# A change to a kernel

A Trainium2 kernel in Tile for eight cores. Each change is traced through the code before it is run; then its result is given, and at the end why.

## The inputs

From the reference program:

~~~python
kernel_name = 'mk_xattn_ffn_d1_seqx_r4_37f202'
~~~

The reference program's inputs, by name, type and shape, before any split over the cores:

~~~text
x: bfloat16 [8, 112, 256]
ctx_1024: bfloat16 [8, 375, 256]
L0_ffn_gate_w: bfloat16 [256, 8]
L0_ffn_w1: bfloat16 [8, 256, 1024]
L0_ffn_b1: bfloat16 [8, 1024]
L0_ffn_w2: bfloat16 [8, 1024, 256]
L0_ffn_b2: bfloat16 [8, 256]
~~~

## The kernel

This version passes the check below.

~~~python
from concourse import mybir
from concourse.replica_groups import CoreAddress, get_dma_mask_from_physical, logical_to_physical_core_id
F32 = mybir.dt.float32
F16 = mybir.dt.float16
BF = mybir.dt.bfloat16
U32 = mybir.dt.uint32
I32 = mybir.dt.int32
ACTF = mybir.ActivationFunctionType
OP = mybir.AluOpType
AX = mybir.AxisListType
T, D, V, E, FF = 112, 256, 375, 8, 1024
NB, JB = 3, 16
CAP = NB * JB
NB2 = 4
H = D // 2
VP, VJ = 125, 3
G = E + 1
EPS = 1e-5
NARM = 512
ALL8 = ("core_a", "core_b", "hbm")
def input_shard_spec():
    return {
        "x": (ALL8, None, None),
        "ctx_1024": (ALL8, None, None),
        "L0_ffn_w1": (ALL8, None, None),
        "L0_ffn_b1": (ALL8, None),
        "L0_ffn_w2": (ALL8, None, None),
    }
def peer_masks(chip, node):
    phys = [logical_to_physical_core_id(8 * chip + r, node) for r in range(8)]
    return [get_dma_mask_from_physical(phys[r], phys[0]) for r in range(1, 8)]
def kernel(tc, ins, outs):
    nc = tc.nc
    x_in, ctx_in = ins["x"], ins["ctx_1024"]
    gw_in = ins["L0_ffn_gate_w"]
    w1_in, b1_in, w2_in, b2_in = (ins["L0_ffn_" + n] for n in ("w1", "b1", "w2", "b2"))
    out = outs[0]
    pe, dve, act, pool = nc.tensor, nc.vector, nc.scalar, nc.gpsimd
    with (
        tc.sbuf_pool(name="sb", bufs=1) as sb,
        tc.psum_pool(name="psH", bufs=3) as psH,
        tc.psum_pool(name="psY", bufs=3) as psY,
        tc.psum_pool(name="psC", bufs=1) as psC,
    ):
        recv = [sb.tile([128, E, CAP + 2 * k], BF, name=f"recv{k}") for k in range(2)]
        recv2 = sb.tile([128, E, 2, NB2, JB], BF, name="recv2")
        yr2 = sb.tile([128, NB2, D], BF, name="yrb")
        every2 = sb.tile([T, E, D], BF, name="every2")
        yr = sb.tile([128, NB - 1, D], BF, name="yr")
        yl = [sb.tile([128, H], BF, name=f"yl{h}") for h in range(2)]
        near = sb.tile([T, 3, D], BF, name="near")
        far = [sb.tile([T, 2, D], BF, name=f"far{i}") for i in range(2)]
        shared = [t[:] for t in (*recv, yr, *yl)] + [near[:], *(t[:] for t in far), recv2[:], yr2[:], every2[:]]
        def dummies(n, ps=psY, cols=512):
            d_ps = ps.tile([128, 512], F32, name="d_ps", tag="y" if ps is psY else "h")
            for _ in range(n):
                pe.matmul(d_ps[:, :cols], lhsT=zeros[:, :128], rhs=zeros[:, :cols], start=True, stop=True)
        with (
            tc.collective(replica_groups=[list(range(8))], shared_outs=shared, sems=NB + 8) as cc,
            tc.manual_schedule(),
        ):
            zeros = sb.tile([128, 512], BF, name="zeros")
            dve.memset(zeros[:], 0.0)
            x_sb = sb.tile([T, D], BF, name="x_sb")
            nc.sync.dma_start(out=x_sb[:], in_=x_in[0])
            ctx = sb.tile([VP, VJ, D], BF, name="ctx")
            nc.scalar.dma_start(out=ctx[:], in_=ctx_in[0].rearrange("(p j) d -> p j d", j=VJ))
            gw = sb.tile([128, 2, E], BF, name="gw")
            nc.sync.dma_start(out=gw[:], in_=gw_in[:, :].rearrange("(k p) e -> p k e", p=128))
            b1r = sb.tile([8, 128], BF, name="b1r")
            nc.sync.dma_start(out=b1r[:], in_=b1_in[0].rearrange("(c p) -> c p", p=128))
            b2a = sb.tile([E, D], BF, name="b2a")
            nc.sync.dma_start(out=b2a[:], in_=b2_in[:, :])
            w1 = sb.tile([128, 2, FF], BF, name="w1")
            for k in range(2):
                for h in range(2):
                    fs = slice(h * FF // 2, (h + 1) * FF // 2)
                    nc.sync.dma_start(out=w1[:, k, fs], in_=w1_in[0, k * 128:(k + 1) * 128, fs])
            w2 = sb.tile([128, 8, D], BF, name="w2")
            for lo, hi in ((0, 2), (2, 5), (5, 8)):
                nc.sync.dma_start(out=w2[:, lo:hi, :],
                                  in_=w2_in[0, lo * 128:hi * 128, :].rearrange("(c p) d -> p c d", p=128))
            act.preload_act_table_set("natural_log_exp_and_others")
            avg = sb.tile([128, 128], BF, name="avg")
            dve.memset(avg[:], 1.0 / D)
            ident = sb.tile([128, 128], BF, name="ident")
            pool.memset(ident[:], 1.0)
            pool.affine_select(out=ident[:], in_=ident[:], compare_op=OP.is_equal, fill=0.0,
                               base=0, pattern=[[-1, 128]], channel_multiplier=1)
            identh = sb.tile([128, 128], F16, name="identh")
            dve.tensor_copy(out=identh[:], in_=ident[:])
            mhalf = sb.tile([T, 1], F32, name="mhalf")
            dve.memset(mhalf[:], -0.5)
            ones_h = sb.tile([1, 128], F16, name="ones_h")
            dve.memset(ones_h[:], 1.0)
            ones_t = sb.tile([T, 128], F16, name="ones_t")
            dve.memset(ones_t[:], 1.0)
            gg = sb.tile([128, 2, 2, G], F16, name="gg")
            dve.memset(gg[:, :, 0, E:G], 1.0 / D)
            dve.memset(gg[:, :, 1, E:G], 0.0)
            utri = sb.tile([T, T], F16, name="utri")
            pool.memset(utri[:], 1.0)
            pool.affine_select(out=utri[:], in_=utri[:], compare_op=OP.is_ge, fill=0.0,
                               base=0, pattern=[[1, T]], channel_multiplier=-1)
            iota_e = sb.tile([T, E], U32, name="iota_e")
            pool.iota(iota_e[:], pattern=[[1, E]], base=0, channel_multiplier=0)
            base_e = sb.tile([1, E], F16, name="base_e")
            pool.iota(base_e[:], pattern=[[128, E]], base=0, channel_multiplier=0,
                      allow_small_or_imprecise_dtypes=True)
            dummies(5)
            dummies(2, cols=128)
            st1 = sb.tile([T, 6], F32, name="st1")
            dve.bn_stats(out=st1[:], in_=x_sb[:])
            mv1 = sb.tile([T, 2], F32, name="mv1")
            dve.bn_aggr(out=mv1[:], in_=st1[:])
            xch = sb.tile([T, D], F16, name="xch")
            dve.tensor_scalar(out=xch[:], in0=x_sb[:], scalar1=mv1[:, 0:1], scalar2=None, op0=OP.subtract)
            xcl = sb.tile([T, D], F16, name="xcl")
            dve.scalar_tensor_tensor(out=xcl[:], in0=x_sb[:], scalar=mv1[:, 0:1], in1=xch[:],
                                     op0=OP.subtract, op1=OP.subtract)
            nmx1 = sb.tile([T, 1], F32, name="nmx1")
            rs1 = sb.tile([T, 1], F32, name="rs1")
            pool.tensor_scalar(out=rs1[:], in0=mv1[:, 1:2], scalar1=EPS, scalar2=None, op0=OP.add)
            pool.tensor_tensor(out=rs1[:], in0=rs1[:], in1=mhalf[:], op=OP.pow)
            nrs1 = sb.tile([T, 1], F32, name="nrs1")
            pool.tensor_scalar(out=nrs1[:], in0=rs1[:], scalar1=-1.0, scalar2=None, op0=OP.mult)
            pool.tensor_scalar(out=nmx1[:], in0=mv1[:, 0:1], scalar1=-1.0, scalar2=None, op0=OP.mult)
            iota_s = sb.tile([T, NB, E, JB], F16, name="iota_s")
            pool.iota(iota_s[:], pattern=[[JB, NB], [128, E], [1, JB]], base=1, channel_multiplier=0,
                      allow_small_or_imprecise_dtypes=True)
            ctxT = sb.tile([128, 2, VJ, VP], BF, name="ctxT")
            cps = [psH.tile([128, VJ, 128], BF, name="c_ps", tag="h") for _ in range(2)]
            xh_ps = psC.tile([128, 2, T], F16, name="xh_ps", tag="c0")
            for k in range(2):
                for j in range(VJ):
                    pe.transpose(cps[k][:, j, :VP], ctx[:, j, k * 128:(k + 1) * 128], ident[:VP, :VP])
                if k == 0:
                    for kk in range(2):
                        pe.transpose(xh_ps[:, kk, :], xch[:, kk * 128:(kk + 1) * 128], identh[:T, :T])
            gm_ps = psY.tile([128, E], F32, name="gm_ps", tag="y")
            for k in range(2):
                pe.matmul(gm_ps[:], lhsT=avg[:], rhs=gw[:, k, :], start=(k == 0), stop=(k == 1))
            xl_ps = psC.tile([128, 2, T], F16, name="xl_ps", tag="c1")
            for k in range(2):
                pe.transpose(xl_ps[:, k, :], xcl[:, k * 128:(k + 1) * 128], identh[:T, :T])
            act.copy(out=ctxT[:, 0, :, :], in_=cps[0][:, :, :VP])
            xhT = sb.tile([128, 2, T], F16, name="xhT")
            dve.tensor_copy(out=xhT[:], in_=xh_ps[:])
            dve.tensor_copy(out=ctxT[:, 1, :, :], in_=cps[1][:, :, :VP])
            xlT = sb.tile([128, 2, T], F16, name="xlT")
            act.copy(out=xlT[:], in_=xl_ps[:])
            s_ps = psH.tile([T, VJ, VP], F32, name="s_ps", tag="h")
            for n, (lhs, k) in enumerate(((xhT, 0), (xhT, 1), (xlT, 0), (xlT, 1))):
                for js in ([slice(0, 1), slice(1, 2), slice(2, 3)] if n == 2 else [slice(0, VJ)]):
                    pe.matmul(s_ps[:, js, :], lhsT=lhs[:, k, :], rhs=ctxT[:, k, js, :], start=(n == 0), stop=(n == 3))
            gc = sb.tile([128, 2, E], F32, name="gc")
            dve.tensor_tensor(out=gc[:], in0=gw[:], in1=gm_ps[:, None, :].broadcast_to([128, 2, E]), op=OP.subtract)
            dve.tensor_copy(out=gg[:, :, 0, :E], in_=gc[:])
            dve.tensor_tensor(out=gg[:, :, 1, :E], in0=gc[:], in1=gg[:, :, 0, :E], op=OP.subtract)
            cg_ps = psY.tile([VP, VJ, 2, G], F32, name="cg_ps", tag="y")
            for j in range(VJ):
                for k in range(2):
                    pe.matmul(cg_ps[:, j, :, :], lhsT=ctxT[:, k, j, :], rhs=gg[:, k, :, :], start=(k == 0), stop=(k == 1))
            xg_ps = psY.tile([T, 2, G], F32, name="xg_ps", tag="y")
            for k in range(2):
                pe.matmul(xg_ps[:], lhsT=xhT[:, k, :], rhs=gg[:, k, :, :], start=(k == 0), stop=False)
            for k in range(2):
                pe.matmul(xg_ps[:, 0, :], lhsT=xlT[:, k, :], rhs=gg[:, k, 0, :], start=False, stop=(k == 1))
            nmx = sb.tile([T, 1], F32, name="nmx")
            junk = sb.tile([T, VJ, VP], BF, name="junk")
            dve.tensor_scalar(out=junk[:], in0=s_ps[:], scalar1=nrs1[:], scalar2=3.0e38,
                              op0=OP.mult, op1=OP.min, accum_out=nmx[:])
            prob = sb.tile([T, VJ, VP], F16, name="prob")
            ssum = sb.tile([T, 1], F32, name="ssum")
            act.activation(out=prob[:], in_=s_ps[:], func=ACTF.Exp, bias=nmx[:], scale=rs1[:], accum_out=ssum[:])
            cg = sb.tile([VP, VJ, G], F32, name="cg")
            dve.tensor_reduce(out=cg[:], in_=cg_ps[:].rearrange("p j h g -> p j g h"), op=OP.add, axis=AX.X)
            cgs = sb.tile([VP, VJ, 2, G], F16, name="cgs")
            dve.tensor_copy(out=cgs[:, :, 0, :], in_=cg[:])
            dve.tensor_tensor(out=cgs[:, :, 1, :], in0=cg[:], in1=cgs[:, :, 0, :], op=OP.subtract)
            xl = sb.tile([T, G], F32, name="xl")
            dve.tensor_reduce(out=xl[:], in_=xg_ps[:].rearrange("p h g -> p g h"), op=OP.add, axis=AX.X)
            pT_ps = [psC.tile([VP, 2, T], F16, name="pT_ps0", tag="c0"), psH.tile([VP, 1, T], F16, name="pT_ps1", tag="h")]
            for j in range(VJ):
                pe.transpose(pT_ps[j // 2][:, j % 2, :], prob[:, j, :], identh[:T, :T])
            rsum = sb.tile([T, 1], F32, name="rsum")
            dve.reciprocal(out=rsum[:], in_=ssum[:])
            dgh = sb.tile([T, T], F16, name="dgh")
            dve.tensor_scalar(out=dgh[:], in0=identh[:T, :T], scalar1=ssum[:], scalar2=None, op0=OP.mult)
            pT = sb.tile([VP, VJ, T], F16, name="pT")
            dve.tensor_copy(out=pT[:, 0:2, :], in_=pT_ps[0][:])
            act.copy(out=pT[:, 2:3, :], in_=pT_ps[1][:])
            lp_ps = psC.tile([T, 2, G], F32, name="lp_ps", tag="c1")
            for j in range(VJ):
                pe.matmul(lp_ps[:], lhsT=pT[:, j, :], rhs=cgs[:, j, :, :], start=(j == 0), stop=(j == VJ - 1))
            u_ps = psY.tile([T, D], F32, name="u_ps", tag="y")
            pe.matmul(u_ps[:], lhsT=dgh[:], rhs=x_sb[:], start=True, stop=False)
            for j in range(VJ):
                pe.matmul(u_ps[:], lhsT=pT[:, j, :], rhs=ctx[:, j, :], start=False, stop=(j == VJ - 1))
            lp = sb.tile([T, G], F32, name="lp")
            dve.tensor_reduce(out=lp[:], in_=lp_ps[:].rearrange("p h g -> p g h"), op=OP.add, axis=AX.X)
            lg = sb.tile([T, G], F32, name="lg")
            dve.scalar_tensor_tensor(out=lg[:], in0=lp[:], scalar=rsum[:], in1=xl[:], op0=OP.mult, op1=OP.add)
            mx8 = sb.tile([T, 8], F32, name="mx8")
            dve.max(out=mx8[:], in_=lg[:, :E])
            nm2 = sb.tile([T, 1], F32, name="nm2")
            dve.scalar_tensor_tensor(out=nm2[:], in0=lg[:, E:G], scalar=-1.0, in1=nmx1[:], op0=OP.mult, op1=OP.add)
            d2 = sb.tile([T, 1], F32, name="d2")
            pool.tensor_scalar(out=d2[:], in0=lg[:, E:G], scalar1=lg[:, E:G], scalar2=-1.0, op0=OP.mult, op1=OP.mult)
            nd2 = sb.tile([T, 1], F32, name="nd2")
            pool.tensor_scalar(out=nd2[:], in0=d2[:], scalar1=EPS, scalar2=None, op0=OP.add)
            ix8 = sb.tile([T, 8], U32, name="ix8")
            dve.max_index(out=ix8[:], in_max=mx8[:], in_values=lg[:, :E])
            oneh = sb.tile([T, E], F16, name="oneh")
            dve.tensor_tensor(out=oneh[:], in0=iota_e[:], in1=ix8[:, 0:1].broadcast_to([T, E]), op=OP.is_equal)
            pos_ps = psC.tile([T, E], F32, name="pos_ps", tag="c0")
            pe.matmul(pos_ps[:], lhsT=ones_h[:, :T], rhs=base_e[:], start=True, stop=False)
            dummies(5, psH, 128)
            pe.matmul(pos_ps[:], lhsT=utri[:], rhs=oneh[:], start=False, stop=True)
            cnt_ps = psC.tile([128, E], F32, name="cnt_ps", tag="c1")
            pe.matmul(cnt_ps[:], lhsT=ones_t[:], rhs=oneh[:], start=True, stop=True)
            sq = sb.tile([T, D], F32, name="sq")
            vs2 = sb.tile([T, 1], F32, name="vs2")
            act.activation(out=sq[:], in_=u_ps[:], func=ACTF.Square, bias=nmx1[:], scale=rsum[:], accum_out=vs2[:])
            lnv = sb.tile([T, 1], F32, name="lnv")
            act.activation(out=lnv[:], in_=vs2[:], func=ACTF.Ln, bias=nd2[:], scale=1.0 / D)
            rs2 = sb.tile([T, 1], F32, name="rs2")
            act.activation(out=rs2[:], in_=lnv[:], func=ACTF.Exp, scale=-0.5)
            xc2 = sb.tile([T, D], F16, name="xc2")
            dve.tensor_scalar(out=xc2[:, :H], in0=u_ps[:, :H], scalar1=rsum[:], scalar2=nm2[:], op0=OP.mult, op1=OP.add)
            junk8 = sb.tile([T, E], F32, name="junk8")
            slot = sb.tile([T, 1], F32, name="slot")
            dve.tensor_tensor_reduce(out=junk8[:], in0=pos_ps[:], in1=oneh[:], scale=1.0, scalar=0.0,
                                     op0=OP.mult, op1=OP.add, accum_out=slot[:])
            act.activation(out=xc2[:, H:], in_=u_ps[:, H:], func=ACTF.Identity, bias=nm2[:], scale=rsum[:])
            nb = sb.tile([T, 1], F32, name="nb")
            pool.tensor_scalar(out=nb[:], in0=mx8[:, 0:1], scalar1=rs2[:], scalar2=-1.0, op0=OP.mult, op1=OP.mult)
            wsum = sb.tile([T, 1], F32, name="wsum")
            act.activation(out=junk8[:], in_=lg[:, :E], func=ACTF.Exp, bias=nb[:], scale=rs2[:], accum_out=wsum[:])
            P = sb.tile([T, NB, E, JB], F16, name="P")
            dve.tensor_scalar(out=P[:], in0=iota_s[:], scalar1=slot[:], scalar2=rs2[:], op0=OP.is_equal, op1=OP.mult)
            msg = [sb.tile([128, E, CAP + 2 * k], BF, name=f"msg{k}") for k in range(2)]
            cnt8 = sb.tile([128, E], F32, name="cnt8")
            dve.max(out=cnt8[:], in_=cnt_ps[:])
            dve.tensor_copy(out=msg[1][:, :, CAP:], in_=cnt8[:, None, 0:1].broadcast_to([128, E, 2]))
            dummies(9, psH, 128)
            for k in range(2):
                for half in range(2):
                    es = slice(4 * half, 4 * half + 4)
                    ps, tag = (psY, "y") if k + half == 2 else (psH, "h")
                    g_ps = ps.tile([128, NB, 4, JB], F32, name="g_ps", tag=tag)
                    pe.matmul(g_ps[:], lhsT=xc2[:, k * 128:(k + 1) * 128], rhs=P[:, :, es, :], start=True, stop=True)
                    dst = msg[k][:, es, :CAP].rearrange("p e (i j) -> p i e j", i=NB)
                    if half == 0:
                        dve.tensor_copy(out=dst, in_=g_ps[:])
                    else:
                        act.copy(out=dst, in_=g_ps[:])
                cc.remote_dma_broadcast_einops(recv[k][:], msg[k][:], remote_sem=cc.sems[NB + 6 if k else 0],
                                               rearrange="R p S f -> S p R f")
            for k in range(2):
                cc.wait_inc(cc.sems[NB + 6 if k else 0], 16, acquire=[recv[k][:]])
            act.preload_act_table(ACTF.Gelu)
            rw = sb.tile([T, 1], F32, name="rw")
            dve.reciprocal(out=rw[:], in_=wsum[:])
            b1T_ps = psC.tile([128, 8], BF, name="b1T_ps", tag="c1")
            pe.transpose(b1T_ps[:], b1r[:], ident[:8, :8])
            Pw = sb.tile([T, NB, E, JB], F16, name="Pw")
            dve.tensor_scalar(out=Pw[:], in0=iota_s[:], scalar1=slot[:], scalar2=rw[:], op0=OP.is_equal, op1=OP.mult)
            b1T = sb.tile([128, 8], F32, name="b1T")
            dve.tensor_copy(out=b1T[:], in_=b1T_ps[:])
            ohr = sb.tile([T, E], F16, name="ohr")
            dve.tensor_scalar(out=ohr[:], in0=oneh[:], scalar1=rw[:], scalar2=None, op0=OP.mult)
            dummies(8, psH, 128)
            y_ps = [psY.tile([128, D], F32, name=f"y_ps{i}", tag="y") for i in range(NB - 1)]
            PT = sb.tile([128, NB, T], F16, name="PT")
            pt_ps = psC.tile([128, NB, T], F16, name="pt_ps", tag="c0")
            for i in range(NB):
                pe.transpose(pt_ps[:, i, :], Pw[:, i, :, :], identh[:T, :T])
            or_ps = psC.tile([E, T], F16, name="or_ps", tag="c1")
            pe.transpose(or_ps[:], ohr[:], identh[:T, :T])
            dve.tensor_copy(out=PT[:], in_=pt_ps[:])
            orT = sb.tile([E, T], F16, name="orT")
            dve.tensor_copy(out=orT[:], in_=or_ps[:])
            x2h = sb.tile([T, D], F16, name="x2h")
            dve.tensor_scalar(out=x2h[:], in0=u_ps[:], scalar1=rsum[:], scalar2=None, op0=OP.mult)
            x2l = sb.tile([T, D], F16, name="x2l")
            dve.scalar_tensor_tensor(out=x2l[:], in0=u_ps[:], scalar=rsum[:], in1=x2h[:],
                                     op0=OP.mult, op1=OP.subtract)
            most = sb.tile([1, E], F32, name="most")
            dve.tensor_copy(out=most[:], in_=recv[1][0:1, :, CAP])
            dve.max(out=most[:], in_=most[:])
            most_i = sb.tile([1, 1], I32, name="most_i")
            dve.tensor_copy(out=most_i[:], in_=most[:, 0:1])
            hT = [sb.tile([128, NB, 128], BF, name=f"hT{c}") for c in range(8)]
            slots = [(psH, "h"), (psH, "h"), (psH, "h"), (psY, "y"), (psC, "c0"), (psC, "c1")]
            h_ps = {}
            def up(c, k):
                if k == 0:
                    ps, tag = slots[c % 6]
                    h_ps[c] = ps.tile([128, NB, E, JB], F32, name="h_ps", tag=tag)
                pe.matmul(h_ps[c][:], lhsT=w1[:, k, c * 128:(c + 1) * 128],
                          rhs=recv[k][:, :, :CAP].rearrange("p r (i j) -> p i r j", i=NB),
                          start=(k == 0), stop=(k == 1))
                if k == 1:
                    for bs in ([slice(0, NB)] if c < 7 else [slice(0, NB - 1), slice(NB - 1, NB)]):
                        act.activation(out=hT[c][:, bs, :], in_=h_ps[c][:, bs].rearrange("p i r j -> p i (r j)"),
                                       func=ACTF.Gelu, bias=b1T[:, c:c + 1], scale=1.0)
            def down(i, cs):
                for c in cs:
                    pe.matmul(y_ps[i][:], lhsT=hT[c][:, i, :], rhs=w2[:, c, :], start=(c == 0), stop=(c == 7))
            l_ps = [psY.tile([128, H], F32, name="l_ps0", tag="y"), psH.tile([128, H], F32, name="l_ps1", tag="h")]
            def last(h, cs):
                for c in cs:
                    pe.matmul(l_ps[h][:], lhsT=hT[c][:, NB - 1, :], rhs=w2[:, c, h * H:(h + 1) * H],
                              start=(c == 0), stop=(c == 7))
            for k in range(2):
                for c in range(2):
                    up(c, k)
            for c in range(2, 8):
                up(c, 0)
                up(c, 1)
                if c >= 5:
                    for i in range(NB - 1):
                        down(i, [c - 5])
            for c, fill in ((3, []), (4, []), (5, [0]), (6, [1]), (7, range(2, 8))):
                for i in range(NB - 1):
                    down(i, [c])
                last(0, fill)
            last(1, range(8))
            yb = sb.tile([128, NB - 1, D], BF, name="yb")
            dve.tensor_copy(out=yb[:, 0, :], in_=y_ps[0][:])
            act.copy(out=yb[:, 1, :], in_=y_ps[1][:])
            lb = [sb.tile([128, H], BF, name=f"lb{h}") for h in range(2)]
            for h in range(2):
                dve.tensor_copy(out=lb[h][:], in_=l_ps[h][:])
            for n, (src, dst) in enumerate(((yb[:].rearrange("p i d -> p (i d)"), yr[:].rearrange("p i d -> p (i d)")),
                                            (lb[0][:], yl[0][:]), (lb[1][:], yl[1][:]))):
                cc.remote_dma_broadcast_einops(dst, src, remote_sem=cc.sems[1 + n], rearrange="R (S a) f -> S (R a) f")
                cc.wait_inc(cc.sems[1 + n], 16, acquire=[dst])
            o_ps = [psC.tile([T, H], F32, name=f"o_ps{h}", tag=f"c{h}") for h in range(2)]
            for h in range(2):
                for n, (lhs, rhs) in enumerate(((identh[:T, :T], x2h), (identh[:T, :T], x2l), (orT[:], b2a))):
                    pe.matmul(o_ps[h][:], lhsT=lhs, rhs=rhs[:, h * H:(h + 1) * H], start=(n == 0), stop=False)
            for i in range(NB - 1):
                for h in range(2):
                    pe.matmul(o_ps[h][:], lhsT=PT[:, i, :], rhs=yr[:, i, h * H:(h + 1) * H], start=False, stop=False)
            res = sb.tile([T, D], BF, name="res")
            for h in range(2):
                pe.matmul(o_ps[h][:], lhsT=PT[:, NB - 1, :], rhs=yl[h][:], start=False, stop=True)
                if h == 0:
                    dve.tensor_copy(out=res[:, :H], in_=o_ps[h][:])
                else:
                    act.copy(out=res[:, H:], in_=o_ps[h][:])
            masks = [bin(m).count("1") for m in peer_masks(0, 0)]
            for arm in tc.SwitchCoreId([mybir.EngineType.Pool, mybir.EngineType.SP], n=NARM):
                rank = arm.logical % 8
                if rank == 0:
                    nc.sync.dma_start(out=out[0], in_=res[:])
                    cc.wait_inc(cc.sems[NB + 1], 2 * sum(masks[:3]), acquire=[near[:]])
                    nc.sync.dma_start(out=out[1:4, :, :].rearrange("r p f -> p r f"), in_=near[:])
                    for i in range(2):
                        rs = slice(4 + 2 * i, 6 + 2 * i)
                        cc.wait_inc(cc.sems[NB + 2 + 5 * i], sum(masks[3 + 2 * i:5 + 2 * i]), acquire=[far[i][:]])
                        nc.sync.dma_start(out=out[rs, :, :].rearrange("r p f -> p r f"), in_=far[i][:])
                else:
                    phys = logical_to_physical_core_id(arm.logical - rank, arm.node_id_4)
                    to = CoreAddress.from_physical(phys)
                    dst = near[:, rank - 1, :] if rank < 4 else far[rank // 2 - 2][:, rank % 2, :]
                    sem = cc.sems[NB + (1 if rank < 4 else 2 if rank < 6 else 7)]
                    for part in ([slice(0, H), slice(H, D)] if rank < 4 else [slice(0, D)]):
                        cc.remote_dma(dst[:, part], res[:, part], remote_sem=sem, pid=to.pnc,
                                      routing_id=to.rid, dma_engine_mask=get_dma_mask_from_physical(arm.pa.phys, phys))
            over = nc.values_load(most_i[0:1, 0:1])
            with tc.If(over > CAP):
                base = sb.tile([T, D], F32, name="base")
                for h in range(2):
                    dve.tensor_copy(out=base[:, h * H:(h + 1) * H], in_=o_ps[h][:])
                wt = sb.tile([T, 1], F32, name="wt")
                dve.tensor_tensor(out=wt[:], in0=wsum[:], in1=rs2[:], op=OP.mult)
                dve.reciprocal(out=wt[:], in_=wt[:])
                iota2 = sb.tile([T, NB2, E, JB], F16, name="iota2")
                pool.iota(iota2[:], pattern=[[JB, NB2], [128, E], [1, JB]], base=CAP + 1, channel_multiplier=0,
                          allow_small_or_imprecise_dtypes=True)
                P2 = sb.tile([T, NB2, E, JB], F16, name="P2")
                dve.tensor_scalar(out=P2[:], in0=iota2[:], scalar1=slot[:], scalar2=rs2[:],
                                  op0=OP.is_equal, op1=OP.mult)
                msg2 = sb.tile([128, E, 2, NB2, JB], BF, name="msg2")
                for k in range(2):
                    g_ps = psH.tile([128, NB2, E, JB], F32, name="g2_ps", tag="h")
                    pe.matmul(g_ps[:], lhsT=xc2[:, k * 128:(k + 1) * 128], rhs=P2[:], start=True, stop=True)
                    dve.tensor_copy(out=msg2[:, :, k, :, :].rearrange("p e i j -> p i e j"), in_=g_ps[:])
                cc.remote_dma_broadcast_einops(recv2[:].rearrange("p r k i j -> p r (k i j)"),
                                               msg2[:].rearrange("p s k i j -> p s (k i j)"),
                                               remote_sem=cc.sems[NB + 3], rearrange="R p S f -> S p R f")
                cc.wait_inc(cc.sems[NB + 3], 16, acquire=[recv2[:]])
                PT2 = sb.tile([128, NB2, T], F16, name="PT2")
                pt_ps = psH.tile([128, NB2, T], F16, name="pt2_ps", tag="h")
                for i in range(NB2):
                    pe.transpose(pt_ps[:, i, :], P2[:, i, :, :], identh[:T, :T])
                dve.tensor_copy(out=PT2[:], in_=pt_ps[:])
                y2_ps = [psY.tile([128, 2, D], F32, name=f"y2_ps{i}", tag="y") for i in range(2)]
                hT2 = [sb.tile([128, NB2, 128], BF, name=f"hTb{c}") for c in range(8)]
                for c in range(8):
                    h_ps = psH.tile([128, NB2, E, JB], F32, name="h2_ps", tag="h")
                    for k in range(2):
                        pe.matmul(h_ps[:], lhsT=w1[:, k, c * 128:(c + 1) * 128],
                                  rhs=recv2[:, :, k, :, :].rearrange("p r i j -> p i r j"),
                                  start=(k == 0), stop=(k == 1))
                    act.activation(out=hT2[c][:], in_=h_ps[:].rearrange("p i r j -> p i (r j)"),
                                   func=ACTF.Gelu, bias=b1T[:, c:c + 1], scale=1.0)
                for i in range(NB2):
                    for c in range(8):
                        pe.matmul(y2_ps[i // 2][:, i % 2, :], lhsT=hT2[c][:, i, :], rhs=w2[:, c, :],
                                  start=(c == 0), stop=(c == 7))
                yb2 = sb.tile([128, NB2, D], BF, name="ybb")
                for i in range(2):
                    dve.tensor_copy(out=yb2[:, 2 * i:2 * i + 2, :], in_=y2_ps[i][:])
                cc.remote_dma_broadcast_einops(yr2[:].rearrange("p i d -> p (i d)"),
                                               yb2[:].rearrange("p i d -> p (i d)"), remote_sem=cc.sems[NB + 4],
                                               rearrange="R (S a) f -> S (R a) f")
                cc.wait_inc(cc.sems[NB + 4], 16, acquire=[yr2[:]])
                o2_ps = psY.tile([T, D], F32, name="o2_ps", tag="y")
                for i in range(NB2):
                    pe.matmul(o2_ps[:], lhsT=PT2[:, i, :], rhs=yr2[:, i, :], start=(i == 0), stop=(i == NB2 - 1))
                res2 = sb.tile([T, D], BF, name="res2")
                dve.scalar_tensor_tensor(out=res2[:], in0=o2_ps[:], scalar=wt[:], in1=base[:],
                                         op0=OP.mult, op1=OP.add)
                cc.remote_dma_broadcast_einops(every2[:], res2[:], remote_sem=cc.sems[NB + 5],
                                               repeat="R p f -> S p R f")
                cc.wait_inc(cc.sems[NB + 5], 16, acquire=[every2[:]])
                nc.sync.dma_start(out=out[:, :, :].rearrange("r p f -> p r f"), in_=every2[:])
~~~

## The check

Each version is built for the chip and then run in the instruction-level simulator with its race detector on. The run must end, and the outputs must be finite and agree with the reference within bounds. A version can fail by a data race, a semaphore race, a deadlock, NaN or inf, wrong values, a read of memory that it has not written, or a refusal by the build. The simulator fills memory that was never written with NaN and refuses most reads of bytes that still belong to an earlier tile. Tile gives a tile its slot at its first write; tiles of one tag take their slots in the order in which the code first writes them, while other ready work may be reordered; a deadlock over slots is found when the kernel is built.

## Change 1, to the kernel above

~~~diff
--- before.py
+++ after.py
@@ -91,6 +91,8 @@
             dve.tensor_copy(out=identh[:], in_=ident[:])
             mhalf = sb.tile([T, 1], F32, name="mhalf")
             dve.memset(mhalf[:], -0.5)
+            one = sb.tile([T, 1], F32, name="one")
+            dve.memset(one[:], 1.0)
             ones_h = sb.tile([1, 128], F16, name="ones_h")
             dve.memset(ones_h[:], 1.0)
             ones_t = sb.tile([T, 128], F16, name="ones_t")
@@ -237,6 +239,8 @@
             pool.tensor_scalar(out=nb[:], in0=mx8[:, 0:1], scalar1=rs2[:], scalar2=-1.0, op0=OP.mult, op1=OP.mult)
             wsum = sb.tile([T, 1], F32, name="wsum")
             act.activation(out=junk8[:], in_=lg[:, :E], func=ACTF.Exp, bias=nb[:], scale=rs2[:], accum_out=wsum[:])
+            rw = sb.tile([T, 1], F32, name="rw")
+            pool.tensor_tensor(out=rw[:], in0=one[:], in1=wsum[:], op=OP.divide)
             P = sb.tile([T, NB, E, JB], F16, name="P")
             dve.tensor_scalar(out=P[:], in0=iota_s[:], scalar1=slot[:], scalar2=rs2[:], op0=OP.is_equal, op1=OP.mult)
             msg = [sb.tile([128, E, CAP + 2 * k], BF, name=f"msg{k}") for k in range(2)]
@@ -260,17 +264,13 @@
             for k in range(2):
                 cc.wait_inc(cc.sems[NB + 6 if k else 0], 16, acquire=[recv[k][:]])
             act.preload_act_table(ACTF.Gelu)
-            rw = sb.tile([T, 1], F32, name="rw")
-            dve.reciprocal(out=rw[:], in_=wsum[:])
             b1T_ps = psC.tile([128, 8], BF, name="b1T_ps", tag="c1")
             pe.transpose(b1T_ps[:], b1r[:], ident[:8, :8])
             Pw = sb.tile([T, NB, E, JB], F16, name="Pw")
             dve.tensor_scalar(out=Pw[:], in0=iota_s[:], scalar1=slot[:], scalar2=rw[:], op0=OP.is_equal, op1=OP.mult)
-            b1T = sb.tile([128, 8], F32, name="b1T")
-            dve.tensor_copy(out=b1T[:], in_=b1T_ps[:])
             ohr = sb.tile([T, E], F16, name="ohr")
             dve.tensor_scalar(out=ohr[:], in0=oneh[:], scalar1=rw[:], scalar2=None, op0=OP.mult)
-            dummies(8, psH, 128)
+            dummies(4, psH, 128)
             y_ps = [psY.tile([128, D], F32, name=f"y_ps{i}", tag="y") for i in range(NB - 1)]
             PT = sb.tile([128, NB, T], F16, name="PT")
             pt_ps = psC.tile([128, NB, T], F16, name="pt_ps", tag="c0")
@@ -278,6 +278,8 @@
                 pe.transpose(pt_ps[:, i, :], Pw[:, i, :, :], identh[:T, :T])
             or_ps = psC.tile([E, T], F16, name="or_ps", tag="c1")
             pe.transpose(or_ps[:], ohr[:], identh[:T, :T])
+            b1T = sb.tile([128, 8], F32, name="b1T")
+            dve.tensor_copy(out=b1T[:], in_=b1T_ps[:])
             dve.tensor_copy(out=PT[:], in_=pt_ps[:])
             orT = sb.tile([E, T], F16, name="orT")
             dve.tensor_copy(out=orT[:], in_=or_ps[:])
@@ -294,6 +296,9 @@
             hT = [sb.tile([128, NB, 128], BF, name=f"hT{c}") for c in range(8)]
             slots = [(psH, "h"), (psH, "h"), (psH, "h"), (psY, "y"), (psC, "c0"), (psC, "c1")]
             h_ps = {}
+            def gelu(c, bs):
+                act.activation(out=hT[c][:, bs, :], in_=h_ps[c][:, bs].rearrange("p i r j -> p i (r j)"),
+                               func=ACTF.Gelu, bias=b1T[:, c:c + 1], scale=1.0)
             def up(c, k):
                 if k == 0:
                     ps, tag = slots[c % 6]
@@ -301,10 +306,8 @@
                 pe.matmul(h_ps[c][:], lhsT=w1[:, k, c * 128:(c + 1) * 128],
                           rhs=recv[k][:, :, :CAP].rearrange("p r (i j) -> p i r j", i=NB),
                           start=(k == 0), stop=(k == 1))
-                if k == 1:
-                    for bs in ([slice(0, NB)] if c < 7 else [slice(0, NB - 1), slice(NB - 1, NB)]):
-                        act.activation(out=hT[c][:, bs, :], in_=h_ps[c][:, bs].rearrange("p i r j -> p i (r j)"),
-                                       func=ACTF.Gelu, bias=b1T[:, c:c + 1], scale=1.0)
+                if k == 1 and c < 6:
+                    gelu(c, slice(0, NB))
             def down(i, cs):
                 for c in cs:
                     pe.matmul(y_ps[i][:], lhsT=hT[c][:, i, :], rhs=w2[:, c, :], start=(c == 0), stop=(c == 7))
@@ -322,7 +325,10 @@
                 if c >= 5:
                     for i in range(NB - 1):
                         down(i, [c - 5])
-            for c, fill in ((3, []), (4, []), (5, [0]), (6, [1]), (7, range(2, 8))):
+            for bs in (slice(0, NB - 1), slice(NB - 1, NB)):
+                for c in (6, 7):
+                    gelu(c, bs)
+            for c, fill in ((3, []), (4, []), (5, []), (6, [0]), (7, range(1, 8))):
                 for i in range(NB - 1):
                     down(i, [c])
                 last(0, fill)
@@ -351,6 +357,7 @@
                     dve.tensor_copy(out=res[:, :H], in_=o_ps[h][:])
                 else:
                     act.copy(out=res[:, H:], in_=o_ps[h][:])
+            mark = sb.tile([1, 1], F32, name="mark")
             masks = [bin(m).count("1") for m in peer_masks(0, 0)]
             for arm in tc.SwitchCoreId([mybir.EngineType.Pool, mybir.EngineType.SP], n=NARM):
                 rank = arm.logical % 8
@@ -363,6 +370,7 @@
                         cc.wait_inc(cc.sems[NB + 2 + 5 * i], sum(masks[3 + 2 * i:5 + 2 * i]), acquire=[far[i][:]])
                         nc.sync.dma_start(out=out[rs, :, :].rearrange("r p f -> p r f"), in_=far[i][:])
                 else:
+                    pool.memset(mark[:], 0.0)
                     phys = logical_to_physical_core_id(arm.logical - rank, arm.node_id_4)
                     to = CoreAddress.from_physical(phys)
                     dst = near[:, rank - 1, :] if rank < 4 else far[rank // 2 - 2][:, rank % 2, :]
~~~

### Trace

1. The hunks in order.
 - New `one` [T,1] F32 in `sb`, set to 1.0 by DVE.
 - `rw` moves up to just after `wsum` and is computed on Pool with `OP.divide`; the DVE reciprocal goes.
 - The `b1T` copy moves below the `or_ps` transpose, which shares tag `c1` (psC, bufs=1) with `b1T_ps`; `dummies(8, ...)` becomes `dummies(4, ...)` in psH.
 - `gelu(c, bs)` is split out of `up`; `up` calls it only for c < 6.
 - After the `up` loop, gelus for c = 6 and 7 run by block range; the fill lists of the `last(0, ...)` loop change.
 - New `mark` [1,1] F32 in `sb`, memset by Pool in the arms with rank != 0.

2. `pool.tensor_tensor(out=rw[:], in0=one[:], in1=wsum[:], op=OP.divide)`. All three operands are [112,1] F32 in SBUF, so Pool touches no PSUM. `one` is written by `dve.memset(one[:], 1.0)` far earlier. `wsum` is the accumulator output of the ACT exp on the line above. Both are tracked cross-engine dependencies. The unit already takes `op=OP.pow` in the same form on `rs1`. The Trainium skill does not list Pool's ALU ops, so the legality of divide rests on no printed rule and remains a small uncertainty. The divisor is a sum of eight exponentials whose largest is about 1, so the quotient is finite and equals the old reciprocal to rounding.

3. Neighbours of that op on Pool: `nb` is before it. The exp needs `nb`, and the divide needs the exp. Pool therefore waits for ACT, and of Pool's results the exp waits only for the earlier `nb`. No instruction before the exp on ACT needs a later Pool result: the `xc2` half uses `nm2` (DVE) and `rsum` (DVE). There is no ring. Any broadcast preparation on Pool behind it is only delayed.

4. Readers of `rw`: `Pw` and `ohr` on DVE, both below the new position and under the same name. The old definition is removed, so no second tile shadows it.

5. Does the `b1T` move lock tag `c1`? First writes of `c1` in code order run `xl_ps`, `lp_ps`, `cnt_ps`, `b1T_ps`, `or_ps`, `h_ps[5]`, `o_ps1`. With one slot, `pe.transpose(or_ps[:], ...)` cannot start until `b1T_ps` is released, and the last access to `b1T_ps` is now `dve.tensor_copy(out=b1T[:], in_=b1T_ps[:])`, three lines below it. The engine queues decide it.
 - PE: transpose into `b1T_ps`, four dummies, three `pt_ps` transposes, then `or_ps`.
 - DVE: `Pw`, `ohr`, `b1T` copy, `PT` copy, `orT` copy.

6. The `b1T` copy needs only the PE transpose into `b1T_ps`, which precedes everything in that PE list. The DVE work in front of it, `Pw` and `ohr`, needs `rw`, `slot` and `oneh`, none of them from `or_ps`. So the copy can finish while PE stands at `or_ps`; then the slot frees and PE goes on. `orT` and `PT` come after the copy on DVE. No cycle exists. The slot is taken at first write and DVE work that is ready can go ahead, so a reader written later in the text is allowed. Only a scheduler that insisted on whole-program text order would stop here, and nothing printed says `manual_schedule` does that.

7. Could `or_ps` overwrite `b1T_ps` before the copy reads it? The release of `b1T_ps` depends on all its accessors, the copy included, so the slot reaches `or_ps` only after it. `h_ps[5]` then waits for `orT`, as before.

8. Is `b1T` written before its first reader? `gelu(0, ...)` comes with `up(0, 1)`... more exactly in the k = 1 pass of the first two c, well below the moved copy. The name is also bound before `gelu` is called.

9. Dummies: one `d_ps` tile whatever n is, so the psH rotation does not move. The matmuls are start and stop with zeros, and nobody reads them.

10. psH first writes from there: `d_ps`, h0, h1, h2, h6, h7, `l_ps1`. h6 needs the earliest free slot of three; gelus for c = 0, 1, 2 are all issued in or before the early trips. With h6 and h7 now held until after the loop, the third slot, released by h2 or an equal, serves `l_ps1`, first written in `last(1, range(8))`, after all gelus. Three live at most: it fits.

11. psY: `u_ps`, the k = 1 half = 1 `g_ps`, h3, then `y_ps[0]`, `y_ps[1]`, `l_ps0`. `g_ps` is evacuated early, `u_ps` ends with `x2l`, h3 with `gelu(3)`. The two y tiles start at c = 5, after `up(3)`; `l_ps0` starts at the c = 6 fill. Three slots for three.

12. Gelu coverage: c = 0..5 take `slice(0, NB)`. The new loop does (6, 0:2), (7, 0:2), (6, 2:3), (7, 2:3). Every block of all eight `hT` tiles is written once. Trips of `down`: c = 5, 6, 7 issue 0, 1, 2; the tail issues 3, 4, 5, 6, 7. Start falls at 0 and stop at 7.

13. `last(0, ...)`: fills [0] at c = 6, then 1..7 at c = 7. That is each index once, start first. `last(0)` index 6 reads `hT[6][:, 2, :]`, written by the third gelu, above it in the code. ACT needs only `up(7, 1)`, already ahead of these matmuls on PE, so no wait loops back. `y_ps` and `l_ps0` sit in separate banks, so interleaved groups do not clear each other's bits; the Trainium skill's PSUM page limits a `first_mm` clear to one bank and the written quadrants.

14. Closure names: `gelu` reads `h_ps`, the dict, at call time; the rebinding `h_ps = psH.tile(...)` sits in the later `If` block. All calls precede it.

15. `mark`: allocated outside, first written in an arm. Pool is among the engines given to `SwitchCoreId`, the tile is 4 bytes of SBUF, and nobody reads it. Only one arm runs per core, and any two writes are on one engine. Rank 0 skips it, but no wait depends on it. How the builder balances Pool counts across arms is not printed; arms already differ in DMAs and waits.

16. Weighing: no ordering, coverage or value fault found. The riskiest new access is the `or_ps` write into the `c1` slot ahead of its reader in the text; it is closed by the `b1T` copy, whose DVE predecessors need nothing from `or_ps`. Smaller residues are divide on Pool and `mark` in the arms. The forecast is a pass; if it failed, a slot deadlock at build would be the likeliest form.

Verdict before the run: it passes the check (chance of passing: 77 in 100).

### Result

The version was refused by the build.

~~~text
AssertionError: tensor_tensor on nc.gpsimd: divide with in0 dt.float32, in1 dt.float32 and out dt.float32 has no Pool-engine datapath: with a floating-point out the Pool engine runs only pow, or add, subtract and mult on floating-point inputs (neuron-cc: NCC_IBIR766 "the Pool engine only supports pow/add/subtract/mult for float TensorTensor", or NCC_IXCG966 / NCC_IXCG083 when in0 is a 32- or 64-bit integer); use nc.vector.tensor_tensor
~~~

## Trying a fix

The message refuses a `tensor_tensor` on `nc.gpsimd` whose op is divide and whose three operands are float32: with a float output Pool runs only pow, add, subtract and mult. The kernel has one such instruction, the line writing `rw` from `one` and `wsum`, added by the change in place of the DVE reciprocal. Step 2 left divide as a small uncertainty and took it for legal beside pow. The repair has to give 1/`wsum` by a permitted op. Moving it to `nc.vector`, as the message suggests, would undo the shift to Pool. Pow with `wsum` as base and a [T, 1] tile of -1.0 as exponent keeps the engine, place and name of `rw`, in the form already used for `rs1` with `mhalf`. No other line uses divide.

~~~diff
--- before.py
+++ after.py
@@ -92,6 +92,6 @@
             mhalf = sb.tile([T, 1], F32, name="mhalf")
             dve.memset(mhalf[:], -0.5)
-            one = sb.tile([T, 1], F32, name="one")
-            dve.memset(one[:], 1.0)
+            mone = sb.tile([T, 1], F32, name="mone")
+            dve.memset(mone[:], -1.0)
             ones_h = sb.tile([1, 128], F16, name="ones_h")
             dve.memset(ones_h[:], 1.0)
@@ -241,5 +241,5 @@
             act.activation(out=junk8[:], in_=lg[:, :E], func=ACTF.Exp, bias=nb[:], scale=rs2[:], accum_out=wsum[:])
             rw = sb.tile([T, 1], F32, name="rw")
-            pool.tensor_tensor(out=rw[:], in0=one[:], in1=wsum[:], op=OP.divide)
+            pool.tensor_tensor(out=rw[:], in0=wsum[:], in1=mone[:], op=OP.pow)
             P = sb.tile([T, NB, E, JB], F16, name="P")
             dve.tensor_scalar(out=P[:], in0=iota_s[:], scalar1=slot[:], scalar2=rs2[:], op0=OP.is_equal, op1=OP.mult)
~~~

Pow on float32 inputs is in the list that the message allows. `wsum` sums eight exponentials, the largest about 1, so the base is positive and the power finite, equal to the reciprocal up to rounding. The constant tile keeps its size and writer, so space and order stay. What the refusal could have hidden is the `b1T_ps` to `or_ps` handover on tag `c1`, the later gelus or `mark` in the arms; their dependencies show no cycle, so a pass is expected. Chance of passing: 85 in 100.

The patched version passed the check.

The run confirms that `OP.pow` on Pool is accepted and that the values still agree; the patched version was not run on a chip. For the check the patch cures the fault, keeps `rw` on Pool and gives up no part of the change. The moved `b1T` copy, the later gelus and `mark` passed together with it, and none was tested alone. The printed code shows no other place to mend.

## Why change 1 failed

Legality on Pool goes by the op as well as by the dtypes and the memory of the operands. The message from the build is the source of that rule, and it leaves divide out for a float output. Before the change, `dve.reciprocal(out=rw[:], in_=wsum[:])` formed the value on another engine, so the restriction did not reach it.

On a chip. The build refuses this version, so no program exists and nothing reaches a chip.

The trace in hindsight. Step 2 reached the deciding line and let it through. It noted that the kernel "already takes `op=OP.pow` in the same form on `rs1`" and then left divide as "a small uncertainty". The acceptance of pow says nothing of divide. The printed code offered a hint: every Pool arithmetic call in the passing kernel uses `add`, `mult` or `pow`, `rs1` is formed as a power with `mhalf` instead of a division, and all three reciprocals, `rsum`, `rw` and `wt`, stand on DVE. Divide was thus the one arithmetic op new to that engine.

Step 16 then ranked the risks the wrong way round: it put the `or_ps` slot first and divide among the "smaller residues". Step 5 also miscounts one distance: the `b1T` copy stands two lines below `pe.transpose(or_ps[:], ...)`, not three. The conclusion of step 6, that the moved copy makes no deadlock, agrees with the patched version, which keeps that move.

To carry over. When a change moves arithmetic to the Pool engine, check the op itself against what that engine runs for a float output: by the message, `tensor_tensor` there takes only pow, or add, subtract and mult on float inputs, so another op accepted in the same form is no evidence.
